# A change to a kernel

A Trainium2 kernel in raw Bass. Each change is traced through the code before it is run; then its result is given, and at the end why.

## The inputs

From the reference program:

~~~python
kernel_name = 'mk_perceiver_d1_seqx_r4_5be24a'
~~~

The reference program's inputs, by name, type and shape:

~~~text
x: float32 [4, 256, 256]
ctx_1024: float32 [4, 4096, 256]
L0_xattn_Wq: float32 [256, 256]
L0_xattn_bq: float32 [256]
L0_xattn_Wk: float32 [256, 256]
L0_xattn_bk: float32 [256]
L0_xattn_Wv: float32 [256, 256]
L0_xattn_bv: float32 [256]
L0_xattn_Wo: float32 [256, 256]
L0_xattn_bo: float32 [256]
L0_attn_c_attn_w: float32 [256, 768]
L0_attn_c_attn_b: float32 [768]
L0_attn_c_proj_w: float32 [256, 256]
L0_attn_c_proj_b: float32 [256]
L0_ffn_phi_w: float32 [2048, 256]
L0_ffn_phi_b: float32 [2048]
L0_ffn_expert_w: float32 [64, 256, 256]
L0_ffn_expert_b: float32 [64, 256]
~~~

## The kernel

This version passes the check below. Parts that the changes do not touch are left out, as marked.

~~~python
from contextlib import ExitStack
import concourse.bass as bass
from concourse import mybir
P = 128
B, S, D = 4, 256, 256
NCTX = 4096
TT = B * S // P
QT = S // P
DH = D // P
CH = 512
J = CH // P
SLOTS = 4
NCH = NCTX // CH
# ... lines 14 to 32 left out
def cross_attention(nc, x_sb, x_stats, x_mv, ident, x, ctx, Wq, bq, Wk, bk, Wv, bv, Wo, bo):
    SCALE = 1.0 / 16.0
    with ExitStack() as st:
        def sb(name, shape, dt=F32):
            return st.enter_context(nc.sbuf_tensor(name, shape, dt))
        def sem(name):
            return st.enter_context(nc.semaphore(name))
# ... lines 40 to 50 left out
        h_nat = sb("h_nat", [P, TT, D])
# ... lines 52 to 58 left out
        bias = {w: sb(f"b_{w}", [P, DH]) for w in "qkv"}
# ... lines 60 to 69 left out
        csum = sb("csum", [P, QT, NCH])
        rowsum = sb("rowsum", [P, QT])
        rinv = sb("rinv", [P, QT])
        att = h_nat
# ... lines 74 to 101 left out
        HALF = B * S // 2
# ... lines 103 to 106 left out
        def _(sp):
# ... lines 108 to 110 left out
            for w, a in (("q", bq), ("k", bk), ("v", bv)):
                sp.dma_start(bias[w][:], a.rearrange("(j p) -> p j", p=P),
                             allow_slow_non_contiguous=True).then_inc(w_in, 16)
            sp.dma_start(bo_all[:], bo.rearrange("(a d) -> a d", a=1).broadcast_to([P, D])).then_inc(w_in, 16)
# ... lines 115 to 126 left out
        def _(pool):
# ... lines 128 to 137 left out
            nc.gpsimd.tensor_tensor(x_sb[:], x_sb[:], bo_all[:].unsqueeze(1).broadcast_to([P, TT, D]),
# ... lines 139 to 147 left out
        def _(pe):
# ... lines 149 to 160 left out
            for s in range(4):
                k = ST_H + s
                bank_free(k)
                for t in range(4):
                    last = nc.tensor.transpose(bank[k % 4][:, t * P:(t + 1) * P],
                                               h_nat[:, (s % 2) * 4 + t, (s // 2) * P:(s // 2 + 1) * P], ident[:])
# ... lines 167 to 183 left out
            for t in range(TT):
                for c in range(DH):
                    last = nc.tensor.matmul(pO[0][:, t:t + 1], qT[:, c, t * P:(t + 1) * P], bias["k"][:, c:c + 1],
# ... lines 187 to 289 left out
        def _(act):
# ... lines 291 to 298 left out
            for s in range(4):
                k = ST_Q + s
                if k % 2:
                    act.wait_ge(pro_mm, k + 1)
                    nc.scalar.activation(qT[:, s // 2, (s % 2) * HALF:(s % 2 + 1) * HALF], bank[k % 4][:], ACT.Identity,
                                         bias=bias["q"][:, s // 2:s // 2 + 1]).then_inc(pro_a, 1)
# ... lines 305 to 314 left out
            def exps(b, c):
# ... lines 316 to 319 left out
                for q in range(QT):
                    if c >= 2:
                        act.wait_ge(probsT_mm, 2 * m + q - 3)
                    nc.scalar.activation(probs[:, c % 2, q, :], scores[:, q, c * CH:(c + 1) * CH], ACT.Exp,
                                         bias=negmax[:, q:q + 1], scale=SCALE,
                                         accum_out=csum[:, q, c:c + 1]).then_inc(exp_a, 1)
# ... lines 326 to 355 left out
        def _(dve):
# ... lines 357 to 365 left out
            for t in range(TT):
                nc.vector.tensor_scalar(h_nat[:, t, :], x_sb[:, t, :], mv[:, t, 0:1], rstd[:, t:t + 1],
                                        ALU.subtract, ALU.mult).then_inc(h_v, 1)
# ... lines 369 to 377 left out
            for s in range(4):
                k = ST_Q + s
                if k % 2 == 0:
                    dve.wait_ge(pro_mm, k + 1)
                    nc.vector.tensor_scalar(qT[:, s // 2, (s % 2) * HALF:(s % 2 + 1) * HALF], bank[k % 4][:],
                                            bias["q"][:, s // 2:s // 2 + 1], None, ALU.add).then_inc(pro_v, 1)
# ... lines 384 to 404 left out
            def scores_out(b, c):
                n = NCH * b + c
                for q in range(QT):
                    dve.wait_ge(scores_mm, 2 * n + q + 1)
                    at_least(dve, exp_a, 2 * n + q + 1 - QT * NCH)
                    nc.vector.tensor_scalar(scores[:, q, c * CH:(c + 1) * CH], pS[q][:], qbk[:, bass.ds(b * QT + q, 1)], None,
                                            ALU.add, ALU.max,
                                            accum_out=cmax[:, q, c:c + 1]).then_inc(scores_v, 1)
# ... lines 413 to 418 left out
            def maxima(b):
# ... lines 420 to 422 left out
                nc.vector.tensor_scalar(negmax[:], rowmax[:], -SCALE, None, ALU.mult).then_inc(negmax_v, 1)
            def normalise(b):
                dve.wait_ge(exp_a, QT * NCH * (b + 1))
                nc.vector.reduce_sum(rowsum[:], csum[:], axis=AX.X).then_inc(sum_v, 1)
# ... lines 427 to 430 left out
                for q in range(QT):
                    nc.vector.tensor_scalar(att[:].rearrange("p t d -> p (t d)")[:, bass.ds((b * QT + q) * D, D)], pO[q][:, 0:D],
                                            rinv[:, q:q + 1], None, ALU.mult).then_inc(att_v, 1)
            def batch_queries(b):
                at_least(dve, scores_mm, QT * NCH * b)
                for part, of_all in ((qk_hi_b, qk_hi), (qk_lo_b, qk_lo)):
                    nc.vector.tensor_copy(part[:], of_all[:, :, bass.ds(b * S, S)].bitcast(F32)).then_inc(qkb_v, 1)
# ... lines 438 to 475 left out
            for k in range(4):
                cols = slice((k % 2) * HALF, (k % 2 + 1) * HALF)
                dve.wait_ge(epi_mm, 4 + k + 1)
                nc.vector.scalar_tensor_tensor(out=zT[:, k // 2, cols], in0=bank[k][:], scalar=bias["v"][:, k // 2:k // 2 + 1],
# ... lines 480 to 487 left out
def phi_places(disp):
    flat = disp[:].rearrange("p t s -> p (t s)")
    SL = disp.shape[2]
# ... lines 491 to 493 left out
def self_attention(nc, x_sb, x_stats, x_mv, ident, disp, ones, phib, qk_dram, c_attn_w, c_attn_b, c_proj_w, c_proj_b, phi_w, phi_b):
    NH = 16
    HD = D // NH
    GH = 4
# ... lines 498 to 503 left out
    SCALE = HD ** -0.5
    MASKED = -3.0e38
    HALF = B * S // 2
    NPART = 3
    Q_STACK = (0, 0, 1, 0, 2, 1)
    K_STACK = (0, 1, 0, 2, 0, 1)
    STACK = len(Q_STACK)
    RING = 4
    with ExitStack() as st:
        def sb(name, shape, dt=F32):
            return st.enter_context(nc.sbuf_tensor(name, shape, dt))
        def sem(name):
            return st.enter_context(nc.semaphore(name))
# ... lines 517 to 524 left out
        h_nat = sb("h2_nat", [P, TT, D])
        hT = sb("h2T", [P, DH, B * S])
        parts = sb("qk_parts", [P, RING, NPART, HALF], BF16)
# ... lines 528 to 540 left out
        oT = h_nat[:].rearrange("p t d -> p (t d)").rearrange("p (c t) -> p c t", c=DH)
# ... lines 542 to 550 left out
        def columns(g, part):
            return psS[(3 * g + part) % 4]
# ... lines 553 to 565 left out
        phi_nat, phi_b_rest, free = phi_places(disp)
# ... lines 567 to 581 left out
        def _(sp):
            sp.dma_start(w_qkv[:], c_attn_w.rearrange("(j p) n -> p j n", p=P)).then_inc(w_in, 16)
            for j in range(DH):
                for u in range(2):
                    for k in range(GH):
                        first = j * P + (u * GH + k) * HD
                        sp.dma_start(w_proj[k * CG + u * HD:k * CG + (u + 1) * HD, j, :],
                                     c_proj_w[first:first + HD, :]).then_inc(w_in, 16)
            sp.dma_start(b_qk[:], c_attn_b[0:2 * D].rearrange("(j p) -> p j", p=P),
                         allow_slow_non_contiguous=True).then_inc(w_in, 16)
            sp.dma_start(b_v[:], c_attn_b[2 * D:3 * D].rearrange("(a d) -> a d", a=1).broadcast_to([P, D])).then_inc(w_in, 16)
            sp.dma_start(b_proj[:], c_proj_b.rearrange("(a d) -> a d", a=1).broadcast_to([P, D])).then_inc(w_in, 16)
            def store_parts(s):
                rows, tokens = qk_stage(s)
                sp.wait_ge(low_g, s + 1)
                sp.dma_start(qk_dram[rows, :, :, tokens].rearrange("c p t -> p c t"), parts[:, s % RING, :, :]).then_inc(parts_out[s % 2], 16)
            def stack_rows(s):
# ... lines 599 to 601 left out
                for r in range(STACK):
                    to, part = (q_rows, Q_STACK[r]) if rows < DH else (k_rows, K_STACK[r])
                    sp.dma_start(to[r * HD:(r + 1) * HD, heads, tokens],
                                 qk_dram[rows, part, :, tokens].rearrange("(h i) t -> i h t", i=HD)).then_inc(rows_in[s], 16)
# ... lines 606 to 610 left out
            sp.dma_start(phi_b_rest, phi_b.rearrange("(a s) -> a s", a=1).broadcast_to([P, phi_b.shape[0]])).then_inc(phi_in, 16)
# ... lines 612 to 615 left out
        def _(pool):
# ... lines 617 to 632 left out
            nc.gpsimd.tensor_tensor(x_sb[:], x_sb[:], b_proj[:].unsqueeze(1).broadcast_to([P, TT, D]),
# ... lines 634 to 640 left out
            def normalise(b, g):
                pool.wait_ge(rinv_v, 2 * (NG * b + g) + 1)
                nc.gpsimd.tensor_tensor(eA[:, g, :, :], eA[:, g, :, :],
                                        rinv[:, g, 0:GH].unsqueeze(2).broadcast_to([P, GH, P]), ALU.mult).then_inc(norm_g, 1)
                pool.wait_ge(rinv_v, 2 * (NG * b + g) + 2)
                nc.gpsimd.tensor_tensor(eB[:, g, :, :], eB[:, g, :, :],
                                        rinv[:, g, GH:].unsqueeze(2).broadcast_to([P, GH, S]), ALU.mult).then_inc(norm_g, 1)
            def low_part(s):
                pool.wait_ge(middle_a, s + 1)
                nc.gpsimd.tensor_tensor(parts[:, s % RING, 2, :], rest[:, s % 2, :], parts[:, s % RING, 1, :],
# ... lines 651 to 675 left out
        def _(pe):
            for s in range(4):
                k = ST_H + s
                pe.wait_ge(h_v, (s // 2 + 1) * 4)
                for t in range(4):
                    last = nc.tensor.transpose(stage_bank(k)[:, t * P:(t + 1) * P],
                                               h_nat[:, (s // 2) * 4 + t, (s % 2) * P:(s % 2 + 1) * P], ident[:])
# ... lines 683 to 701 left out
            def score(b, g, part):
                G = NG * b + g
                to = columns(g, part)
                if part == 0:
                    at_least(pe, exp_a, 2 * GH * (G - 1))
                    for h in range(GH):
                        first = bass.ds(b * S, P)
                        nc.tensor.matmul(to[:, h * P:(h + 1) * P], q_rows[:, g * GH + h, first], k_rows[:, g * GH + h, first],
                                         start=h == 0, stop=False)
                    last = nc.tensor.matmul(to[:], ident_bf[:], causal[:].unsqueeze(1).broadcast_to([P, GH, P]), start=False, stop=True)
                else:
                    at_least(pe, exp_a, 2 * GH * (G - 1) + HEADS_DONE[part])
                    for i in range(2):
                        head = g * GH + 2 * (part - 1) + i
                        nc.tensor.matmul(to[:, i * S:(i + 1) * S], q_rows[:, head, bass.ds(b * S + P, P)],
                                         k_rows[:, head, bass.ds(b * S, S)], start=i == 0, stop=False)
                    last = nc.tensor.matmul(to[:].rearrange("p (h k) -> p h k", h=2)[:, :, P:S], ident_bf[:],
                                            causal[:].unsqueeze(1).broadcast_to([P, 2, P]), start=False, stop=True)
# ... lines 720 to 762 left out
            for part in range(3):
                score(0, 0, part)
# ... lines 765 to 799 left out
        def _(act):
            def high_part(s):
# ... lines 802 to 805 left out
                nc.scalar.activation(parts[:, s % RING, 0, :], stage_bank(qk_number(s))[:], ACT.Identity,
                                     bias=b_qk[:, rows:rows + 1]).then_inc(high_a, 1)
            def middle_part(s):
                act.wait_ge(rest_v, s + 1)
                nc.scalar.copy(parts[:, s % RING, 1, :], rest[:, s % 2, :]).then_inc(middle_a, 1)
# ... lines 811 to 820 left out
            def exps(b, g, part):
                act.wait_ge(nmax_v, 3 * (NG * b + g) + part + 1)
                if part == 0:
                    for h in range(GH):
                        nc.scalar.activation(eA[:, g, h, :], columns(g, part)[:, h * P:(h + 1) * P], ACT.Exp,
                                             bias=nmax[:, g, h:h + 1],
                                             accum_out=esum[:, g, h:h + 1]).then_inc(exp_a, 1)
                else:
                    for i in range(2):
                        h = 2 * (part - 1) + i
                        nc.scalar.activation(eB[:, g, h, :], columns(g, part)[:, i * S:(i + 1) * S], ACT.Exp,
                                             bias=nmax[:, g, GH + h:GH + h + 1],
                                             accum_out=esum[:, g, GH + h:GH + h + 1]).then_inc(exp_a, 1)
# ... lines 834 to 836 left out
            for part in range(3):
                exps(0, 0, part)
# ... lines 839 to 867 left out
        def _(dve):
            nc.vector.tensor_scalar(ve[:], x_mv[:, :, 1], LN_EPS, None, ALU.add).then_inc(ve_v, 1)
            dve.wait_ge(rstd_g, 1)
            for t in range(TT):
                nc.vector.tensor_scalar(h_nat[:, t, :], x_sb[:, t, :], x_mv[:, t, 0:1], rstd[:, t:t + 1],
                                        ALU.subtract, ALU.mult).then_inc(h_v, 1)
            def rest_of(s):
# ... lines 875 to 877 left out
                nc.vector.scalar_tensor_tensor(out=rest[:, s % 2, :], in0=stage_bank(qk_number(s))[:], scalar=b_qk[:, rows:rows + 1],
                                               in1=parts[:, s % RING, 0, :], op0=ALU.add, op1=ALU.subtract).then_inc(rest_v, 1)
# ... lines 880 to 884 left out
            def maxima(b, g, part):
                unit = 3 * (NG * b + g) + part
                heads = GH if part == 0 else 2
                first = (0, GH, GH + 2)[part]
                dve.wait_ge(s_mm, unit + 1)
                nc.vector.reduce_max(nmax[:, g, first:first + heads], columns(g, part)[:].rearrange("p (h k) -> p h k", h=heads),
                                     axis=AX.X, negate=True).then_inc(nmax_v, 1)
            def invert_sums(b, g, late):
                G = NG * b + g
                e = (eA, eB)[late]
                first = late * GH
                dve.wait_ge(exp_a, 2 * GH * G + (late + 1) * GH)
                if g == 0:
                    dve.wait_ge(consts_g, 5)
                    nc.vector.tensor_tensor(e[:, 0, 0:3, :], e[:, 0, 0:3, :], focus[:, :, 0:(late + 1) * P], ALU.mult).then_inc(focus_v, 1)
                    dve.wait_ge(focus_v, 2 * b + late + 1)
                    nc.vector.reduce_sum(esum[:, 0, first:first + 3], e[:, 0, 0:3, :], axis=AX.X).then_inc(fsum_v, 1)
                    dve.wait_ge(fsum_v, 2 * b + late + 1)
                nc.vector.reciprocal(rinv[:, g, first:first + GH], esum[:, g, first:first + GH]).then_inc(rinv_v, 1)
# ... lines 904 to 908 left out
            def values(s):
                dve.wait_ge(pro_mm, ST_V + s + 1)
                nc.vector.tensor_tensor(v_all[:, 2 * s:2 * s + 2, :], stage_bank(ST_V + s)[:].rearrange("p (t d) -> p t d", t=2),
                                        b_v[:].unsqueeze(1).broadcast_to([P, 2, D]), ALU.add).then_inc(pro_v, 1)
            for s in range(4):
                rest_of(s)
            for s in range(4):
                values(s)
            for s in range(4, QK_FIRST):
                rest_of(s)
            for part in range(3):
                maxima(0, 0, part)
            invert_sums(0, 0, 0)
            maxima(0, 1, 0)
            rest_of(6)
            invert_sums(0, 0, 1)
            rest_of(7)
            maxima(0, 1, 1)
            invert_sums(0, 1, 0)
            maxima(0, 1, 2)
            invert_sums(0, 1, 1)
            maxima(0, 2, 0)
            def phi_bias_part(r):
                rows = slice(0, 96 - 32 * r)
                if r:
                    dve.wait_ge(left_v, r)
                nc.vector.tensor_copy(phib[rows, :], phi_b_rest[rows, :]).then_inc(phib_v, 1)
            def phi_bias_rest(r):
                rows = slice(0, 64 - 32 * r)
                dve.wait_ge(phib_v, r + 1)
                nc.vector.tensor_tensor(phi_b_rest[rows, :], phi_b_rest[rows, :], phib[rows, :], ALU.subtract).then_inc(left_v, 1)
            def batch(b, last):
                for g in range(NG):
                    more = g + 2 < NG or not last
                    if more:
                        maxima(*following(b, g, 2), 1)
                        invert_sums(*following(b, g, 2), 0)
                        maxima(*following(b, g, 2), 2)
                    transposed(b, g)
                    if more:
                        invert_sums(*following(b, g, 2), 1)
                    if g + 3 < NG or not last:
                        maxima(*following(b, g, 3), 0)
                    if last and g == 0:
                        phi_bias_rest(0)
            batch(0, False)
            nc.vector.memset(ones[:], 0.0).then_inc(ones_v, 1)
            dve.wait_ge(ones_v, 1)
            for r in range(3):
                nc.vector.memset(ones[32 * r:32 * r + 1, :], 1.0).then_inc(ones_v, 1)
            dve.wait_ge(phi_in, 16)
            phi_bias_part(0)
            with dve.Fori(1, B - 1) as b:
                batch(b, False)
            batch(B - 1, True)
            for r in range(1, 3):
                phi_bias_part(r)
                if r < 2:
                    phi_bias_rest(r)
            dve.wait_ge(xb_g, 1)
            for t in range(TT):
                dve.wait_ge(out_mm, t + 1)
                nc.vector.tensor_tensor(x_sb[:, t, :], bank[t][:, 0:D], x_sb[:, t, :], ALU.add).then_inc(out_v, 1)
                if t:
                    row_statistics(dve, nc, x_sb, x_stats, x_mv, t - 1, out_v, t, xst_v, xmv_v)
            row_statistics(dve, nc, x_sb, x_stats, x_mv, TT - 1, out_v, TT, xst_v, xmv_v)
def soft_moe(nc, x_sb, x_mv, ident, disp, ones, phib, expert_w, expert_b, out):
    NE, HID = expert_w.shape[0], expert_w.shape[2]
    SL = disp.shape[2]
    NS = SL // NE
    ST = SL // P
    EPT = P // NS
    LB = SL // 512
    WS = 3
    NU = LB * TT
    EB = NE // LB
# ... lines 985 to 993 stand in the diff
        def sb(name, shape, dt=F32):
            return st.enter_context(nc.sbuf_tensor(name, shape, dt))
        def sem(name):
            return st.enter_context(nc.semaphore(name))
        comb = sb("comb", [P, TT, SL])
        phiT = sb("phiT", [P, DH, SL])
        hT = sb("h3T", [P, DH, B * S])
        w_more = sb("w_more", [P, WS - 1, SL])
        h_nat = sb("h3_nat", [P, TT, D])
        xc = sb("xc", [P, 2 * RING, D])
        xh = sb("xh", [P, 2, D])
        xhT = sb("xhT", [P, 2, DH, P])
        ve = sb("ve3", [P, TT])
        rstd = sb("rstd3", [P, TT])
        power = sb("power3", [P, TT])
        sstats = sb("sstats", [P, 2, 6])
        smv = sb("smv", [P, RING, 2, 2])
        sve = sb("sve", [P, RING, 2])
        srstd = sb("srstd", [P, RING, 2])
        snmr = sb("snmr", [P, RING, 2])
        dmax = sb("dmax", [P, LB, EB])
        dsum = sb("dsum", [P, LB, EB])
        dinv = sb("dinv", [P, LB, EB])
        cneg = sb("cneg", [P, TT, NS])
        csum = sb("csum3", [P, TT, NS])
        cinv = sb("cinv", [P, TT, NS])
        phi_nat, _, _ = phi_places(disp)
        mixed = phiT[:].rearrange("p a s -> p (a s)").rearrange("p (k d) -> p k d", k=ST)
        w_exp = [a.rearrange("p (n c h) -> p n c h", n=EPT, c=DH)
                 for a in (w_more[:, 0, :], w_more[:, 1, :], hT[:].rearrange("p a t -> p (a t)"))]
        bank = [st.enter_context(nc.psum_tensor(f"pf{i}", [P, 512], F32)) for i in range(8)]
        psL, psT, psE, psC = bank[0:4], bank[4:6], bank[6:8], bank[0:2]
        psY = bank[2:8] + bank[0:2]
        def psX(s):
            return bank[(4 + s // 2) % 8][:, (s % 2) * D:(s % 2 + 1) * D]
        w_in, eb_in = [sem(f"w3_in{k}") for k in range(WS)], sem("eb_in")
        ve_v, rstd_g, h_v = sem("ve3_v"), sem("rstd3_g"), sem("h3_v")
        const_g = sem("const3_g")
        pro_mm, pro_v, pro_a = sem("pro3_mm"), sem("pro3_v"), sem("pro3_a")
        L_mm, L_a = sem("L_mm"), sem("L_a")
        dmax_v, dsub_v, dexp_a, dsum_v, dinv_v, dmul_g = (sem(n) for n in ("dmax_v", "dsub_v", "dexp_a", "dsum_v", "dinv_v", "dmul_g"))
        cneg_v, cslot_a, csub_g, cexp_a, csum_v, cinv_v, cmul_g = (sem(n) for n in (
            "cneg_v", "cslot_a", "csub_g", "cexp_a", "csum3_v", "cinv_v", "cmul_g"))
        cT_mm, cT_a = sem("cT_mm"), sem("cT_a")
        xs_mm, clip_v, sst_v, smv_v, sve_v, srstd_g, snmr_v, tanh_a = (sem(n) for n in (
            "xs_mm", "clip_v", "sst_v", "smv_v", "sve_v", "srstd_g", "snmr_v", "tanh_a"))
        xT_mm, xT_a, e_mm, mixed_v = sem("xT_mm"), sem("xT_a"), sem("e_mm"), sem("mixed_v")
        y_mm, y_v, out_done = sem("y_mm"), sem("y_v"), sem("out_done")
        NPHI = DH * LB
        NH = 4
        def by_expert(a):
            return a.rearrange("p (n s) -> p n s", s=NS)
        def by_slot(a):
            return a.rearrange("p (n s) -> p s n", s=NS)
# ... lines 1048 to 1054 stand in the diff
            experts = expert_w.rearrange("(k n) (c p) h -> k p n c h", n=EPT, p=P)
            def load(k):
                sp.dma_start(w_exp[k % WS], experts[k]).then_inc(w_in[k % WS], 16)
            for k in range(WS - 1):
                load(k)
            sp.wait_ge(L_mm, LB * TT)
            for j in range(EPT):
                sp.dma_start(mixed[j * NS:(j + 1) * NS, :, :],
                             expert_b.rearrange("(k n) h -> n k h", n=EPT)[j:j + 1].broadcast_to([NS, ST, HID])).then_inc(eb_in, 16)
            load(WS - 1)
            for k in range(WS, ST):
                sp.wait_ge(e_mm, k - WS + 1)
                load(k)
            rows = out.rearrange("b (q p) d -> (b q) p d", p=P)
            for t in range(TT):
                sp.wait_ge(y_v, t + 1)
                sp.dma_start(rows[t], x_sb[:, t, :]).then_inc(out_done, 16)
            sp.wait_ge(out_done, 16 * TT)
        @block.gpsimd
        def _(pool):
            nc.gpsimd.memset(power[:], -0.5).then_inc(const_g, 1)
            pool.wait_ge(const_g, 1)
            pool.wait_ge(ve_v, 1)
            nc.gpsimd.tensor_tensor(rstd[:], ve[:], power[:], ALU.pow).then_inc(rstd_g, 1)
            def divide_dispatch(u):
                t, cols = unit(u)
                pool.wait_ge(dinv_v, u + 1)
                part = by_expert(disp[:, t, cols])
                nc.gpsimd.tensor_tensor(part, part, dinv[:, u % LB, :].unsqueeze(2).broadcast_to([P, EB, NS]),
                                        ALU.mult).then_inc(dmul_g, 1)
            def subtract_combine(c):
# ... lines 1086 to 1120 stand in the diff
                for j in range(4):
                    last = nc.tensor.transpose(bank[s][:, j * P:(j + 1) * P],
                                               phi_nat[:, (s % LB) * 4 + j, (s // LB) * P:(s // LB + 1) * P], ident[:])
                last.then_inc(pro_mm, 1)
            for s in range(NH):
                pe.wait_ge(pro_a, s + 1)
                pe.wait_ge(h_v, (s // 2 + 1) * 4)
                for t in range(4):
                    last = nc.tensor.transpose(bank[s][:, t * P:(t + 1) * P],
                                               h_nat[:, (s // 2) * 4 + t, (s % 2) * P:(s % 2 + 1) * P], ident[:])
                last.then_inc(pro_mm, 1)
            pe.wait_ge(pro_v, 2)
            pe.wait_ge(pro_a, NPHI + 2)
            def logit(u):
                t, cols = unit(u)
                at_least(pe, dsub_v, u - 3)
                nc.tensor.matmul(psL[u % 4][:], ones[0:96, :], phib[0:96, cols], start=True, stop=False)
                for c in range(DH):
# ... lines 1139 to 1156 stand in the diff
                    at_least(pe, cT_a, LB * c + k - 1)
                    for j in range(4):
                        last = nc.tensor.transpose(psC[k % 2][:, j * P:(j + 1) * P],
                                                   comb[:, c, (4 * k + j) * P:(4 * k + j + 1) * P], ident[:])
                    last.then_inc(cT_mm, 1)
            def transpose_inputs(s):
                pe.wait_ge(tanh_a, s + 1)
                at_least(pe, xT_a, s - 1)
                for c in range(DH):
                    last = nc.tensor.transpose(psT[s % 2][:, c * P:(c + 1) * P], xh[:, s % 2, c * P:(c + 1) * P], ident[:])
                last.then_inc(xT_mm, 1)
            def experts(s):
                pe.wait_ge(xT_a, s + 1)
                pe.wait_ge(w_in[s % WS], 16 * (s // WS + 1))
                at_least(pe, mixed_v, s - 1)
                for n in range(EPT):
                    rows = slice(n * NS, (n + 1) * NS)
                    for c in range(DH):
# ... lines 1175 to 1197 stand in the diff
                        pe.wait_ge(clip_v, EARLY + 4)
                    transpose_combine(c)
                if s == 1:
                    pe.wait_ge(clip_v, EARLY)
                if s:
                    experts(s - 1)
            experts(ST - 1)
            pe.wait_ge(clip_v, ST)
            for t in range(TT):
                pe.wait_ge(cT_a, LB * (TT if t >= TT - 2 else t + 1))
# ... lines 1208 to 1218 stand in the diff
                act.wait_ge(pro_mm, s + 1)
                nc.scalar.copy(phiT[:, s // LB, (s % LB) * 512:(s % LB + 1) * 512], bank[s][:]).then_inc(pro_a, 1)
            for s in (1, 3):
                act.wait_ge(pro_mm, NPHI + s + 1)
                nc.scalar.copy(hT[:, s % 2, (s // 2) * HALF:(s // 2 + 1) * HALF], bank[s][:]).then_inc(pro_a, 1)
            def logits_out(u):
                t, cols = unit(u)
                act.wait_ge(L_mm, u + 1)
                nc.scalar.copy(comb[:, t, cols], psL[u % 4][:]).then_inc(L_a, 1)
            def dispatch_exp(u):
# ... lines 1229 to 1241 stand in the diff
            def combine_out(c):
# ... lines 1243 to 1257 stand in the diff
                at_least(act, xT_mm, s - 1)
                nc.scalar.activation(xh[:, s % 2, :], xc[:, s % (2 * RING), :], ACT.Tanh, bias=snmr[:, q % RING, s % 2:s % 2 + 1],
                                     scale=srstd[:, q % RING, s % 2:s % 2 + 1]).then_inc(tanh_a, 1)
# ... lines 1261 to 1275 stand in the diff
            dve.wait_ge(rstd_g, 1)
            for t in range(TT):
                nc.vector.tensor_scalar(h_nat[:, t, :], x_sb[:, t, :], x_mv[:, t, 0:1], rstd[:, t:t + 1],
                                        ALU.subtract, ALU.mult).then_inc(h_v, 1)
            for s in (0, 2):
                dve.wait_ge(pro_mm, NPHI + s + 1)
                nc.vector.tensor_copy(hT[:, s % 2, (s // 2) * HALF:(s // 2 + 1) * HALF], bank[s][:]).then_inc(pro_v, 1)
            def dispatch_max(u):
                t, cols = unit(u)
                dve.wait_ge(L_a, u + 1)
                at_least(dve, dsub_v, u - LB + 1)
                nc.vector.reduce_max(dmax[:, u % LB, :], by_expert(comb[:, t, cols]), axis=AX.X).then_inc(dmax_v, 1)
            def dispatch_subtract(u):
                t, cols = unit(u)
                dve.wait_ge(dmax_v, u + 1)
                nc.vector.tensor_tensor(by_expert(disp[:, t, cols]), by_expert(psL[u % 4][:]),
                                        dmax[:, u % LB, :].unsqueeze(2).broadcast_to([P, EB, NS]), ALU.subtract).then_inc(dsub_v, 1)
            def dispatch_sum(u):
                t, cols = unit(u)
                dve.wait_ge(dexp_a, u + 1)
                at_least(dve, dinv_v, u - LB + 1)
                nc.vector.reduce_sum(dsum[:, u % LB, :], by_expert(disp[:, t, cols]), axis=AX.X).then_inc(dsum_v, 1)
            def dispatch_invert(u):
                dve.wait_ge(dsum_v, u + 1)
                at_least(dve, dmul_g, u - LB + 1)
                nc.vector.reciprocal(dinv[:, u % LB, :], dsum[:, u % LB, :]).then_inc(dinv_v, 1)
            def combine_max(c):
                dve.wait_ge(L_a, LB * (c + 1))
                nc.vector.reduce_max(cneg[:, c, :], by_slot(comb[:, c, :]), axis=AX.X, negate=True).then_inc(cneg_v, 1)
            def combine_invert(c):
                if c < SLOTWISE:
                    dve.wait_ge(cslot_a, NS * (c + 1))
                else:
                    dve.wait_ge(cexp_a, c - SLOTWISE + 1)
                    nc.vector.reduce_sum(csum[:, c, :], by_slot(comb[:, c, :]), axis=AX.X).then_inc(csum_v, 1)
# ... lines 1311 to 1330 stand in the diff
                for s in (2 * q, 2 * q + 1):
                    nc.vector.tensor_scalar(xc[:, s % (2 * RING), :], psX(s), LOW, HIGH, ALU.max, ALU.min).then_inc(clip_v, 1)
                for s in (2 * q, 2 * q + 1):
                    dve.wait_ge(clip_v, s + 1)
                    at_least(dve, smv_v, s - 1)
                    nc.vector.bn_stats(sstats[:, s % 2, :], xc[:, s % (2 * RING), :]).then_inc(sst_v, 1)
                for s in (2 * q, 2 * q + 1):
                    dve.wait_ge(sst_v, s + 1)
                    nc.vector.bn_aggr(smv[:, q % RING, s % 2, :], sstats[:, s % 2, :]).then_inc(smv_v, 1)
                dve.wait_ge(smv_v, 2 * q + 2)
                nc.vector.tensor_scalar(sve[:, q % RING, :], smv[:, q % RING, :, 1], LN_EPS, None, ALU.add).then_inc(sve_v, 1)
            def input_shift(q):
                dve.wait_ge(srstd_g, q + 1)
                nc.vector.scalar_tensor_tensor(out=snmr[:, q % RING, :], in0=smv[:, q % RING, :, 0], scalar=-1.0,
                                               in1=srstd[:, q % RING, :], op0=ALU.mult, op1=ALU.mult).then_inc(snmr_v, 1)
            def outputs(s):
                dve.wait_ge(e_mm, s + 1)
                nc.vector.tensor_tensor(mixed[:, s, :], psE[s % 2][:, 0:HID], mixed[:, s, :], ALU.add).then_inc(mixed_v, 1)
# ... lines 1349 to 1377 stand in the diff
def perceiver_block(nc, x, ctx, Wq, bq, Wk, bk, Wv, bv, Wo, bo, c_attn_w, c_attn_b, c_proj_w, c_proj_b,
                    phi_w, phi_b, expert_w, expert_b, out):
    with ExitStack() as st:
        x_sb = st.enter_context(nc.sbuf_tensor("x_sb", [P, TT, D], F32))
        x_stats = st.enter_context(nc.sbuf_tensor("x_stats", [P, TT, 6], F32))
        x_mv = st.enter_context(nc.sbuf_tensor("x_mv", [P, TT, 2], F32))
        ident = st.enter_context(nc.sbuf_tensor("ident", [P, P], F32))
        cross_attention(nc, x_sb, x_stats, x_mv, ident, x, ctx, Wq, bq, Wk, bk, Wv, bv, Wo, bo)
        SL = phi_w.shape[0]
        disp = st.enter_context(nc.sbuf_tensor("disp", [P, TT, SL], F32))
        ones = st.enter_context(nc.sbuf_tensor("ones", [P, P], BF16))
        phib = st.enter_context(nc.sbuf_tensor("phib", [P, SL], BF16))
        qk_dram = nc.dram_tensor("qk_parts_dram", (4, 3, P, B * S), BF16).ap()
        self_attention(nc, x_sb, x_stats, x_mv, ident, disp, ones, phib, qk_dram, c_attn_w, c_attn_b, c_proj_w, c_proj_b, phi_w, phi_b)
        soft_moe(nc, x_sb, x_mv, ident, disp, ones, phib, expert_w, expert_b, out)
_INS = ["x", "ctx_1024", "L0_xattn_Wq", "L0_xattn_bq", "L0_xattn_Wk", "L0_xattn_bk", "L0_xattn_Wv", "L0_xattn_bv",
        "L0_xattn_Wo", "L0_xattn_bo", "L0_attn_c_attn_w", "L0_attn_c_attn_b", "L0_attn_c_proj_w", "L0_attn_c_proj_b",
        "L0_ffn_phi_w", "L0_ffn_phi_b", "L0_ffn_expert_w", "L0_ffn_expert_b"]
def kernel(**inputs):
    import numpy as np
    import concourse.bacc as bacc
    from concourse.bass_utils import run_bass_kernel_spmd
    nc = bacc.Bacc("TRN2", target_bir_lowering=False, num_devices=1)
    arrays, args = {}, []
    for name in _INS:
        a = np.ascontiguousarray(inputs[name])
        arrays[f"in_{name}_dram"] = a
        args.append(nc.dram_tensor(f"in_{name}_dram", a.shape, mybir.dt.from_np(a.dtype), kind="ExternalInput").ap())
    out = nc.dram_tensor("out_dram", (B, S, D), F32, kind="ExternalOutput").ap()
    perceiver_block(nc, *args, out)
    r = run_bass_kernel_spmd(nc, [arrays], core_ids=[0])
    return r.results[0]["out_dram"]
~~~

## The check

Each version is built for the chip and then run in the instruction-level simulator with its race detector on. The run must end, and the outputs must be finite and agree with the reference within bounds. A version can fail by a data race, a semaphore race, a deadlock, NaN or inf, wrong values, a read of memory that it has not written, or a refusal by the build. The simulator fills memory that was never written with NaN and refuses most reads of bytes that still belong to an earlier tile.

## Change 1, to the kernel above

~~~diff
--- before.py
+++ after.py
@@ -985,9 +985,9 @@
     EARLY = 8
     PAIRS = ST // 2
     RING = 3
-    CPART = 4
     SLOTWISE = 5
-    EARLY_MAX = 4
+    PER_STEP = 4
+    FIRST_SLOTS = 7
     LOW, HIGH = -33000.0, 65000.0
     HALF = B * S // 2
     with ExitStack() as st:
@@ -1048,7 +1048,9 @@
         def unit(u):
             return u // LB, slice(u % LB * 512, (u % LB + 1) * 512)
         def turned_at(s):
-            return s - 7 if 7 <= s < 7 + TT else None
+            return s // 2 - 4 if s >= 8 and s % 2 == 0 else None
+        def slots_at(s):
+            return 8 if s < 4 else 4
         block = st.enter_context(nc.Block())
         @block.sync
         def _(sp):
@@ -1086,35 +1088,34 @@
                 pool.wait_ge(cneg_v, c + 1)
                 row = by_expert(comb[:, c, :])
                 nc.gpsimd.tensor_tensor(row, row, cneg[:, c, :].unsqueeze(1).broadcast_to([P, NE, NS]), ALU.add).then_inc(csub_g, 1)
-            def divide_combine(c):
+            def divide_combine(c, k):
                 pool.wait_ge(cinv_v, c + 1)
+                part = by_expert(comb[:, c, k * 512:(k + 1) * 512])
+                nc.gpsimd.tensor_tensor(part, part, cinv[:, c, :].unsqueeze(1).broadcast_to([P, EB, NS]),
+                                        ALU.mult).then_inc(cmul_g, 1)
+            def divide_all(c):
                 for k in range(LB):
-                    part = by_expert(comb[:, c, k * 512:(k + 1) * 512])
-                    nc.gpsimd.tensor_tensor(part, part, cinv[:, c, :].unsqueeze(1).broadcast_to([P, EB, NS]),
-                                            ALU.mult).then_inc(cmul_g, 1)
+                    divide_combine(c, k)
             def input_scale(q):
                 pool.wait_ge(sve_v, q + 1)
                 nc.gpsimd.tensor_tensor(srstd[:, q % RING, :], sve[:, q % RING, :], power[:, 0:2], ALU.pow).then_inc(srstd_g, 1)
             for u in range(NU):
                 divide_dispatch(u)
-                if u in (16, 24):
-                    divide_combine(u // 8 - 2)
-            for q in range(3):
+                if u in (17, 18, 19, 20, 25, 26, 27, 28):
+                    divide_combine(u // 8 - 2, (u - 1) % 4)
+            for q in range(5):
                 input_scale(q)
+            divide_all(2)
             subtract_combine(SLOTWISE)
-            input_scale(3)
-            input_scale(4)
-            divide_combine(2)
             subtract_combine(SLOTWISE + 1)
-            divide_combine(3)
+            divide_all(3)
             input_scale(5)
             subtract_combine(SLOTWISE + 2)
-            divide_combine(SLOTWISE - 1)
             input_scale(6)
-            divide_combine(SLOTWISE)
+            divide_all(4)
             input_scale(7)
-            divide_combine(SLOTWISE + 1)
-            divide_combine(SLOTWISE + 2)
+            for c in range(SLOTWISE, TT):
+                divide_all(c)
         @block.tensor
         def _(pe):
             for s in range(NPHI):
@@ -1139,18 +1140,17 @@
                     last = nc.tensor.matmul(psL[u % 4][:], hT[:, c, t * P:(t + 1) * P], phiT[:, c, cols],
                                             start=False, stop=c == DH - 1)
                 last.then_inc(L_mm, 1)
-            def early_inputs(t):
-                pe.wait_ge(dmul_g, LB * t + EARLY // 4)
-                for s in range(EARLY):
+            def early_inputs(t, s):
+                pe.wait_ge(dmul_g, LB * t + s // 4 + 1)
+                return nc.tensor.matmul(psX(s), disp[:, t, s * P:(s + 1) * P], h_nat[:, t, :],
+                                        start=t == 0 and s % 2 == 0, stop=t == TT - 1, skip_group_check=True)
+            def slot_inputs(s, first, end):
+                for t in range(first, end):
+                    pe.wait_ge(dmul_g, LB * t + s // 4 + 1)
                     last = nc.tensor.matmul(psX(s), disp[:, t, s * P:(s + 1) * P], h_nat[:, t, :],
                                             start=t == 0 and s % 2 == 0, stop=t == TT - 1, skip_group_check=True)
-                if t == TT - 1:
-                    last.then_inc(xs_mm, EARLY)
-            def slot_inputs(s):
-                for t in range(TT):
-                    last = nc.tensor.matmul(psX(s), disp[:, t, s * P:(s + 1) * P], h_nat[:, t, :],
-                                            start=t == 0, stop=t == TT - 1)
-                last.then_inc(xs_mm, 1)
+                if end == TT:
+                    last.then_inc(xs_mm, 1)
             def transpose_combine(c):
                 for k in range(LB):
                     pe.wait_ge(cmul_g, LB * c + k + 1)
@@ -1175,23 +1175,28 @@
                         last = nc.tensor.matmul(psE[s % 2][rows, 0:HID], xhT[:, s % 2, c, rows], w_exp[s % WS][:, n, c, :],
                                                 start=c == 0, stop=c == 1)
                 last.then_inc(e_mm, 1)
-            for u in range(LB):
+            for u in range(NU):
                 logit(u)
-            for t in range(TT):
-                if t + 1 < TT:
-                    for u in range(LB * (t + 1), LB * (t + 2)):
-                        logit(u)
-                early_inputs(t)
+                if u >= 2 * LB:
+                    for s in range(2 * (u % LB), 2 * (u % LB) + 2):
+                        early_inputs(u // LB - 2, s)
+            for s in range(EARLY):
+                early_inputs(TT - 2, s)
+            for s in range(EARLY, EARLY + 4):
+                pe.wait_ge(dsub_v, NU - LB + 1 + (s - EARLY) // 2)
+                slot_inputs(s, 0, TT - 1)
+            for s in range(EARLY):
+                last = early_inputs(TT - 1, s)
+            last.then_inc(xs_mm, EARLY)
+            for s in range(EARLY, EARLY + 4):
+                slot_inputs(s, TT - 1, TT)
             pe.wait_ge(dsub_v, NU)
-            pe.wait_ge(dmul_g, NU)
-            slot_inputs(EARLY)
-            slot_inputs(EARLY + 1)
             for s in range(ST):
                 if s == 0:
                     pe.wait_ge(clip_v, 4)
                 transpose_inputs(s)
-                if EARLY + 2 + s < ST:
-                    slot_inputs(EARLY + 2 + s)
+                if EARLY + 4 + s < ST:
+                    slot_inputs(EARLY + 4 + s, 0, TT)
                 c = turned_at(s)
                 if c is not None:
                     if c == 0:
@@ -1208,11 +1213,13 @@
                 for s in range(ST):
                     if t == 0:
                         pe.wait_ge(mixed_v, s + 1)
-                    if t == TT - 4 and s == 0:
+                    if t == 1 and s == 0:
                         pe.wait_ge(mixed_v, ST)
                     last = nc.tensor.matmul(psY[t][:, 0:HID], comb[:, t, s * P:(s + 1) * P], mixed[:, s, :],
                                             start=s == 0, stop=s == ST - 1)
                 last.then_inc(y_mm, 1)
+                if TT // 2 + t < TT:
+                    transpose_combine(TT // 2 + t)
         @block.scalar
         def _(act):
             for s in range(NPHI):
@@ -1229,13 +1236,12 @@
                 t, cols = unit(u)
                 act.wait_ge(dsub_v, u + 1)
                 nc.scalar.activation(disp[:, t, cols], disp[:, t, cols], ACT.Exp).then_inc(dexp_a, 1)
-            def slotwise_exps(part):
-                c = part * CPART // NS
+            def slot_exp(i):
+                c, p = i // NS, i % NS
                 act.wait_ge(cneg_v, c + 1)
-                for p in range(part * CPART % NS, part * CPART % NS + CPART):
-                    column = by_slot(comb[:, c, :])[:, p, :]
-                    nc.scalar.activation(column, column, ACT.Exp, bias=cneg[:, c, p:p + 1],
-                                         accum_out=csum[:, c, p:p + 1]).then_inc(cslot_a, 1)
+                column = by_slot(comb[:, c, :])[:, p, :]
+                nc.scalar.activation(column, column, ACT.Exp, bias=cneg[:, c, p:p + 1],
+                                     accum_out=csum[:, c, p:p + 1]).then_inc(cslot_a, 1)
             def combine_exp(c):
                 act.wait_ge(csub_g, c - SLOTWISE + 1)
                 nc.scalar.activation(comb[:, c, :], comb[:, c, :], ACT.Exp).then_inc(cexp_a, 1)
@@ -1243,15 +1249,18 @@
                 for k in range(LB):
                     act.wait_ge(cT_mm, LB * c + k + 1)
                     nc.scalar.copy(comb[:, c, k * 512:(k + 1) * 512], psC[k % 2][:]).then_inc(cT_a, 1)
-            parts = SLOTWISE * NS // CPART
             logits_out(0)
-            for u in range(NU):
-                if u + 1 < NU:
-                    logits_out(u + 1)
-                dispatch_exp(u)
-                if u >= 6:
-                    slotwise_exps(u - 6)
-            part = NU - 6
+            logits_out(1)
+            slot = 0
+            for v in range(NU + 1):
+                if v:
+                    dispatch_exp(v - 1)
+                if v + 2 < NU:
+                    logits_out(v + 2)
+                if v >= FIRST_SLOTS:
+                    for _ in range(PER_STEP):
+                        slot_exp(slot)
+                        slot += 1
             for s in range(ST):
                 q = s // 2
                 act.wait_ge(snmr_v, q + 1)
@@ -1261,15 +1270,16 @@
                 act.wait_ge(xT_mm, s + 1)
                 at_least(act, e_mm, s - 1)
                 nc.scalar.copy(xhT[:, s % 2, :, :].rearrange("p c s -> p (c s)"), psT[s % 2][:, 0:DH * P]).then_inc(xT_a, 1)
-                for _ in range(2):
-                    if part < parts:
-                        slotwise_exps(part)
-                        part += 1
-                if s in (3, 5, 7):
-                    combine_exp(SLOTWISE + s // 2 - 1)
+                for _ in range(min(slots_at(s), SLOTWISE * NS - slot)):
+                    slot_exp(slot)
+                    slot += 1
+                if s in (5, 8, 11):
+                    combine_exp(SLOTWISE + s // 3 - 1)
                 c = turned_at(s)
                 if c is not None:
                     combine_out(c)
+            for c in range(TT // 2, TT):
+                combine_out(c)
         @block.vector
         def _(dve):
             nc.vector.tensor_scalar(ve[:], x_mv[:, :, 1], LN_EPS, None, ALU.add).then_inc(ve_v, 1)
@@ -1311,20 +1321,18 @@
                     dve.wait_ge(csum_v, c - SLOTWISE + 1)
                 nc.vector.reciprocal(cinv[:, c, :], csum[:, c, :]).then_inc(cinv_v, 1)
             dispatch_max(0)
-            for u in range(NU + 2):
-                if u + 1 < NU:
-                    dispatch_max(u + 1)
-                if u < NU:
-                    dispatch_subtract(u)
-                if u and u - 1 < NU:
-                    dispatch_sum(u - 1)
-                if u >= 2:
-                    dispatch_invert(u - 2)
-                if u in (4, 11, 18, 25):
-                    combine_max((u - 4) // 7)
-                if u in (16, 24):
-                    combine_invert(u // 8 - 2)
-            combine_max(EARLY_MAX)
+            for v in range(NU + 1):
+                if v < NU:
+                    dispatch_subtract(v)
+                if v + 1 < NU:
+                    dispatch_max(v + 1)
+                if v:
+                    dispatch_sum(v - 1)
+                    dispatch_invert(v - 1)
+                if v in (4, 11, 18, 25):
+                    combine_max((v - 4) // 7)
+                if v in (16, 24):
+                    combine_invert(v // 8 - 2)
             def input_statistics(q):
                 dve.wait_ge(xs_mm, 2 * q + 2)
                 at_least(dve, tanh_a, 2 * (q - RING + 1))
@@ -1349,29 +1357,30 @@
             input_statistics(0)
             input_statistics(1)
             input_shift(0)
-            combine_max(SLOTWISE)
             input_statistics(2)
             input_shift(1)
             input_statistics(3)
             input_shift(2)
-            combine_max(SLOTWISE + 1)
+            combine_max(4)
             input_shift(3)
             input_statistics(4)
             combine_invert(2)
             input_shift(4)
-            combine_max(SLOTWISE + 2)
+            combine_max(SLOTWISE)
             dve.wait_ge(eb_in, 16 * EPT)
             for s in range(1, ST + 2):
                 if s >= 2:
                     outputs(s - 2)
-                if s in (2, 6):
-                    combine_invert(SLOTWISE + s // 4 - 2)
-                if s in (5, 7, 9):
-                    combine_invert(SLOTWISE + (s - 5) // 2)
+                if s in (2, 4):
+                    combine_max(SLOTWISE + s // 2)
                 if s in (6, 8, 10):
                     input_statistics(s // 2 + 2)
                 if s in (7, 9, 11):
                     input_shift(s // 2 + 2)
+                if s in (5, 12, 13):
+                    combine_invert({5: 3, 12: 4, 13: 5}[s])
+            for c in range(SLOTWISE + 1, TT):
+                combine_invert(c)
             for t in range(TT):
                 dve.wait_ge(y_mm, t + 1)
                 nc.vector.tensor_tensor(x_sb[:, t, :], psY[t][:, 0:HID], x_sb[:, t, :], ALU.add).then_inc(y_v, 1)
~~~

### Trace

1. The hunks, in order.
 - Constants: `CPART` and `EARLY_MAX` go; `PER_STEP = 4` and `FIRST_SLOTS = 7` come in.
 - `turned_at` now gives c = 0..3 at s = 8, 10, 12, 14; `slots_at` is new.
 - gpsimd: `divide_combine(c, k)` handles one 512-column block of `comb` (`cinv_v`, `cmul_g`). The queue order of `input_scale`, `subtract_combine` and `divide_all` changes (`srstd_g`, `csub_g`).
 - tensor: `early_inputs` and `slot_inputs` are split by t (`psX`, `dmul_g`, `xs_mm`). Four of the eight `transpose_combine` calls move into the output loop, and the `mixed_v` wait there moves to t == 1.
 - scalar: `slot_exp(i)` works singly, logits lead by two, `combine_exp` is at s = 5, 8, 11, and late `combine_out` calls are added.
 - vector: the dispatch loop is reordered, and `combine_max` and `combine_invert` are moved.

2. Sizes. `psY[t][:, 0:HID]` is added to `x_sb[:, t, :]`, so HID = 256. `turned_at` and `u // 8 - 2` fit LB = 4, SL = 2048, ST = 16, NU = 32. `w_more[:, 0, :]` has 2048 columns = EPT·2·256, so EPT = 4, NS = 32, NE = 64, EB = 16. In `divide_combine`, `part` is [P, 16, 32] and `cinv` is broadcast over EB = 16, so the shapes agree. It is an SBUF-only operation, legal on gpsimd.

3. Do the early `psX` groups keep their partial sums? `psX(0..7)` lie in banks 4..7, two per bank. `start=t == 0 and s % 2 == 0` clears the bank at the even s. The odd s then finds clear bits and overwrites, as the Trainium skill's PSUM page describes for `first_mm` used only on the first matmul in a bank. At u = 8 the calls are s = 0, 1 with t = 0; at u = 31 they are s = 6, 7 with t = 5; t = 6 and t = 7 follow. Every t occurs once, in order, so the sums hold.

4. Are banks 0 and 1 free for `psX(8..11)`? The wait is `dsub_v` ≥ 29 + (s − 8) // 2: 29 for s = 8, 9 and 30 for s = 10, 11. `dsub_v` 29 means that unit 28, the last user of bank 0, has been subtracted; 30 means unit 29, bank 1. The scalar copy of each came before, through `L_a` and `dmax_v`. s = 12..15 use banks 2, 3 after `dsub_v` ≥ 32. `xs_mm` gets 8, then one per slot. DVE reads bank 0 only at `xs_mm` 10, when both halves are complete. Closed by those counts.

5. Does the dispatch loop still turn? DVE trip v needs `L_a` v + 2 for `dispatch_max(v + 1)` and `dexp_a` v for the sum. ACT trip v − 1 issues `logits_out(v + 1)`, and trip v begins with `dispatch_exp(v - 1)`, which needs `dsub_v` v, produced by DVE trip v − 1. PE `logit(u)` needs `dsub_v` u − 3. At v = 0, ACT has already queued copies 0 and 1. At v = 32 only sum 31 and invert 31 remain. No circle there.

6. The slot counters. ACT trips 7..32 issue 26·4 = 104 slots. s = 0..3 add 32, giving 136, and s = 4..9 add 24, giving 160 = 5·32. `combine_invert(0)` at v = 16 needs `cslot_a` 32, reached after ACT trip 14; `combine_invert(1)` at v = 24 needs 64, after trip 22. `combine_invert(2)` needs 96, after trip 30. c = 3 reaches 128 at s = 2 and c = 4 reaches 160 at s = 9. Slots of c = 4 begin at s = 3 and need `cneg_v` 5, from `combine_max(4)`, which precedes `input_shift(3)`. These meet.

7. The gpsimd tail in new order: `input_scale` 0..4, `divide_all(2)`, `subtract_combine` 5 and 6, `divide_all(3)`, `input_scale(5)`, `subtract_combine` 7, `input_scale(6)`, `divide_all(4)`, `input_scale(7)`, then `divide_all` 5..7. `divide_all(c)` opens with `pool.wait_ge(cinv_v, c + 1)`. So `input_scale(7)` sits behind a wait for `cinv_v` ≥ 5. Where does DVE give the fifth increment?

8. `cinv_v` is raised in `combine_invert`, once per call. Calls in DVE program order: v = 16 (c = 0), v = 24 (c = 1), `combine_invert(2)` among the statistics, then in the s loop `{5: 3, 12: 4, 13: 5}`, and after that loop c = 6 and 7. After s = 5 the count is 4; the fifth comes at s = 12.

9. The s loop on DVE before that point. `if s in (7, 9, 11): input_shift(s // 2 + 2)` gives q = 5, 6, 7. At s = 7, `dve.wait_ge(srstd_g, 6)` needs `input_scale(5)`; ahead of it gpsimd needs `cneg_v` 7 (DVE s = 2) and `cinv_v` 4 (DVE s = 5), both earlier, so it is met. At s = 9, `srstd_g` 7 needs `cneg_v` 8 (s = 4) and `sve_v` 7 (`input_statistics(6)` at s = 8), so it is met.

10. At s = 11, `input_shift(7)` waits for `srstd_g` ≥ 8. Increments so far are those of `input_scale` 0..6, which is 7. The eighth belongs to `input_scale(7)`, behind `divide_all(4)`, whose `divide_combine(4, 0)` waits for `cinv_v` ≥ 5. That increment comes from `combine_invert(4)` at DVE s = 12, behind the stopped `input_shift(7)`. Each queue is in order: a wait holds everything after it. The circle is DVE s = 11 → gpsimd `input_scale(7)` → gpsimd `divide_all(4)` → DVE s = 12.

11. Could another increment open it? `srstd_g` is raised only in `input_scale` and `cinv_v` only in `combine_invert`, both printed; no earlier call of `combine_invert(4)` exists in the new order. The initial values are what the counts assume, since waits for 1 and upwards follow from zero. The circle does not depend on timing.

12. Can the run get that far? PE s = 8 needs `clip_v` 12, given by `input_statistics(5)` at DVE s = 6, and `cmul_g` 4, from units 17..20. ACT s = 8 runs `combine_exp(6)`, whose `csub_g` 2 is already there. `combine_out(0)` alternates with the transposes through `cT_a`. PE s = 10 needs `tanh_a` 11, from `snmr_v` 6 (`input_shift(5)`), so `outputs(9)` at DVE s = 11 is reached. ACT stops at s = 14, waiting for `snmr_v` 8.

13. The late transposes use banks 0 and 1 beside `psY[t]` in banks 2..7 and then 0, 1. `cT_a` ≥ 32 for t ≥ 6 puts the last copy out first. No earlier fault appears here.

14. Weighing: the accumulations, bank reuse and slot counts traced above close. The circle of steps 10 and 11 is certain on every schedule, and no race was found ahead of it. The forecast is a run that never ends, with DVE held on `srstd_g` and gpsimd held on `cinv_v`.

Verdict before the run: it deadlocks (chance of passing: 2 in 100).

### Result

The version deadlocked.

~~~text
DeadlockException: Deadlock detected!
simulate(): machine quiescent with 61 timeline(s) still parked — deadlock:
  core 0 I-5393: parked on SemWait { wait: SyncWait { sync_type: semaphore, id: 226, ant_name: Some("e_mm"), wait_mode: sem_ge_imm, wait_value: Some(13), wait_reg: None }, receive_overhead_ns: 0 }
  core 0 I-5534: parked on SemWait { wait: SyncWait { sync_type: semaphore, id: 212, ant_name: Some("cinv_v"), wait_mode: sem_ge_imm, wait_value: Some(5), wait_reg: None }, receive_overhead_ns: 35 }
  core 0 I-6272: parked on SemWait { wait: SyncWait { sync_type: semaphore, id: 227, ant_name: Some("mixed_v"), wait_mode: sem_ge_imm, wait_value: Some(11), wait_reg: None }, receive_overhead_ns: 29 }
[cut]
~~~

## Trying a fix

Step 10 found this circle: `cinv_v` 5 is gpsimd's wait in `divide_all(4)`, and `mixed_v` 11, PE's in `experts(12)`, follows from DVE's stop at s = 11. `input_scale(7)` must precede `divide_all(4)`; its own input needs only DVE s = 10, and the moved `combine_invert` schedule stays.

~~~diff
--- before.py
+++ after.py
@@ -1113,6 +1113,6 @@
             subtract_combine(SLOTWISE + 2)
             input_scale(6)
+            input_scale(7)
             divide_all(4)
-            input_scale(7)
             for c in range(SLOTWISE, TT):
                 divide_all(c)
~~~

`input_scale(7)` now waits only for `sve_v` 8, from `input_statistics(7)` at DVE s = 10, so `input_shift(7)` is released and s = 12 raises `cinv_v` to 5. Its ring slot was last read for q = 4, covered by `tanh_a` 10. No earlier consumer needs `divide_all(4)`: its first is the output loop's `transpose_combine(4)`. The risk is a fault in the output loop, which the failed run never reached, though its bank and `cT_a` counts close. Chance of passing: 88 in 100.

The patched version passed the check.

The run confirms the circle as the fault and shows no further one behind it; the patched version was not run on a chip. The patch cures it: one call moves up, and the change's other reorderings stay. `divide_all(4)` now also waits behind `sve_v` 8. The definition of `at_least`, on which the `tanh_a` 10 of the try rests, is among the left-out lines; the printed wait for `mixed_v` 11 fits its reading as a wait for at least that count. By the code, calling `combine_invert(4)` at DVE s = 10 would open the circle too; no run tested that.

## Why change 1 failed

The deciding rule is that a wait holds every later call on its queue: the Trainium skill's PSUM page calls the VectorE and GpSimdE queues strict FIFO, and the order of the calls stands in the printed code. In the passing kernel `combine_invert(4)` came at DVE s = 6 and brought `cinv_v` to 6 there, ahead of `input_shift(7)` at s = 11. A chip would hang too: the failing version's waits cannot be met, and the Trainium skill's page on hangs lists unsatisfiable waits as a cause.

The trace in hindsight. The forecast of a deadlock was right, and steps 7 to 10 decided it. The message bears out the gpsimd half of step 14; the pass after one moved call bears out the DVE half.

Step 1 is wrong on one point: `early_inputs` was already called once per t and is now split by s; only `slot_inputs` is split by t. Step 2 inferred LB = 4 and ST = 16 from the code's constants; `e_mm` 13 fits `load(15)`. Step 5 did not follow the `dmul_g` waits of `early_inputs` through the dispatch loop; the patched version keeps that code and passed, which settles it for the simulator. The same holds for the accumulation and bank reuse in steps 3, 4 and 13.

To carry over. When a change reorders work on in-order queues that wait on each other, list each queue's waits and increments in program order, and check that no wait stands ahead of a call on its own queue whose result the other queues need before that wait can be satisfied.
